# A change to a kernel

A Trainium2 kernel in Tile. Each change is traced through the code before it is run; then its result is given, and at the end why.

## The inputs

From the reference program:

~~~python
kernel_name = 'mk_gnn_preln_d1_gnn_r8_06bf6d'
_drawn_inputs = setup_inputs
def setup_inputs(seed: int=0):
    np.random.seed(seed)
    _w = jnp.asarray
    def _rec_inputs():
        import jax
        import jax.numpy as jnp
        _gk = jax.random.key(seed)
        x = -0.0003713 + 1 * jax.random.normal(jax.random.fold_in(_gk, 1), (12500, 256), jnp.float32)
        _s = jax.random.randint(jax.random.fold_in(_gk, 2), (100000,), 0, 12500, jnp.int32)
        _d = jax.random.randint(jax.random.fold_in(_gk, 3), (100000,), 0, 12500, jnp.int32)
        _loop = jnp.arange(12500, dtype=jnp.int32)
        src = jnp.concatenate([_s, _d, _loop])
        dst = jnp.concatenate([_d, _s, _loop])
        _o = jnp.argsort(dst, stable=True)
        src = src[_o]
        dst = dst[_o]
        edge_type_8 = jax.random.randint(jax.random.fold_in(_gk, 12), (212500,), 0, 8, jnp.int32)
        return (x, src, dst, edge_type_8)
    x, src, dst, edge_type_8 = _rec_inputs()
    def _L0_gnn_setup():
        import jax, jax.numpy as jnp
        import numpy as np
        N_NODES = 6250
        N_EDGES = 100000
        IN_FEAT = 256
        OUT_FEAT = 256
        NUM_RELS = 8
        ALPHA = 0.5
        key = jax.random.key(seed)
        k1, k2, k3, k4, k5, k6 = jax.random.split(key, 6)
        x = jax.random.normal(k1, (N_NODES, IN_FEAT), dtype=jnp.float32)
        edge_index = jax.random.randint(k2, (2, N_EDGES), 0, N_NODES, dtype=jnp.int64)
        edge_type = jax.random.randint(k3, (N_EDGES,), 0, NUM_RELS, dtype=jnp.int64)
        gain = float(np.sqrt(2.0))
        lim_w = gain * float(np.sqrt(6.0 / (IN_FEAT + OUT_FEAT)))
        weight = jax.random.uniform(k4, (NUM_RELS, IN_FEAT, OUT_FEAT), dtype=jnp.float32, minval=-lim_w, maxval=lim_w)
        loop_weight = jax.random.uniform(k5, (IN_FEAT, OUT_FEAT), dtype=jnp.float32, minval=-lim_w, maxval=lim_w)
        h_bias = jnp.zeros((OUT_FEAT,), dtype=jnp.float32)
        return {'edge_index': edge_index, 'x': x, 'edge_type': edge_type, 'weight': weight, 'h_bias': h_bias, 'loop_weight': loop_weight}
    _L0_gnn_all = _L0_gnn_setup()
    _L0_gnn_in = {k: v for k, v in _L0_gnn_all.items() if k in ('weight', 'h_bias', 'loop_weight')}
    del _L0_gnn_all
    return {'x': x, 'src': src, 'dst': dst, 'edge_type_8': edge_type_8, 'L0_gnn_weight': _L0_gnn_in['weight'], 'L0_gnn_h_bias': _L0_gnn_in['h_bias'], 'L0_gnn_loop_weight': _L0_gnn_in['loop_weight']}
def setup_inputs(seed=0):
    import zlib
    import numpy as np
    out = dict(_drawn_inputs(seed))
    spreads = {'L0_gnn_h_bias': (0.0, 0.31)}
    factors = {}
    for name, (base, spread) in spreads.items():
        noise = np.random.default_rng([zlib.crc32(name.encode()), seed]).standard_normal(out[name].shape)
        drawn = base * np.exp(spread * noise) if base else spread * noise
        out[name] = jnp.asarray(drawn.astype(out[name].dtype))
    for name, factor in factors.items():
        out[name] = (out[name] * factor).astype(out[name].dtype)
    return out
~~~

## The kernel

This version passes the check below. Parts that the changes do not touch are left out, as marked.

~~~python
import dataclasses
from contextlib import ExitStack
import concourse.bass as bass
import concourse.tile as tile
from concourse import mybir
from concourse.masks import make_identity, make_lower_triangular
from concourse._compat import with_exitstack
F32 = mybir.dt.float32
BF16 = mybir.dt.bfloat16
U8 = mybir.dt.uint8
I32 = mybir.dt.int32
AF = mybir.ActivationFunctionType
ALU = mybir.AluOpType
AX = mybir.AxisListType
PSUM = bass.MemoryType.PSUM
DRAM = bass.MemoryType.DRAM
SYNC_DEP = mybir.DependencyInfo(mybir.DependencyClass.Sync, mybir.DependencyReason.DATA)
DVE = mybir.EngineType.DVE
SP = mybir.EngineType.SP
ACT = mybir.EngineType.Activation
P = 128
EPS = 1e-5
ALPHA = 0.5
# ... lines 24 to 30 stand in the diff
SHIFT = 6
LASTS = 22
PLACES = 32
TURNS = 256
NEAR = 8
WIN = 22
TAPER = 2
REACH = ((0, 13), (5, 17))
GROUP = 128
SLOTS = 6
CLEARED = 3
RING = GROUP * SLOTS
MSGS = 66
AHEAD = 64
STARTED = 24
STEEP = 2
NARROW = 170
SLOPE = 5
NEXT = 24
CLOSE = 8
SINGLE = 26
FETCH = 4
SOURCES = 32
# ... lines 54 to 60 stand in the diff
LEAD = 4
PAIR = 2
LAG = 1
BANKS = 4
DELAY = 6
REST = 3
SOON = 8
BATCH = 4
SHARED = 3
# ... lines 70 to 79 stand in the diff
OVERDUE = 24
REGS = 16
class Plan:
    def __init__(self, N, E):
        U = PAIR * P
        first = RAW * U
        self.NU = NU = -(-E // U) if E <= first else RAW + -(-(E - first) // EDGES)
        self.EU = E - (NU - 1) * U if E <= first else E - first - (NU - RAW - 1) * EDGES
        self.NB = NB = 1 + -(-max(0, NU - RAW) // P)
        self.NT = NU * PAIR - (1 if self.EU <= P else 0)
        self.rate = N / E * EDGES
        s = 6.5 * (E / 4) ** 0.5 + EDGES
        lines = [(U, 0), (EDGES, first - RAW * EDGES)]
        last = (1.05 * EDGES, 1.05 * (first - RAW * EDGES) - 0.05 * E - 0.8 * EDGES + s)
        self.low = [(a * N / E, (b - s) * N / E) for a, b in [*lines, last]]
# ... lines 95 to 99 left out
        self.NG = len(self.starts)
        self.last = [
            min([NU - 1, *(int((e + 2 - b) / a) + 1 for a, b in self.low)]) for e in self.ends]
        self.last[-1] = NU - 1
# ... lines 104 to 106 left out
        self.blocks = [
            [k for k in range(1, NB)
             if max(a * (RAW + P * (k - 1)) + b for a, b in self.low) <= e + NEAR
             and max(a * min(NU - 1, RAW + P * k - 1) + b for a, b in self.high) + WIN + LASTS + 2 >= s]
            for s, e in zip(self.starts[::XG], self.starts[XG::XG] + [N])]
        self.typed = min([q for q, b in enumerate(self.blocks) if b], default=len(self.blocks))
        assert XG * self.typed >= SLOTS
def general_path(tc, x, src, dst, etype, bias, out, h32, w, wl, ident):
    nc = tc.nc
    N, D = x.shape
    E = src.shape[0]
    KC = D // P
    R = w.shape[2] // D
    with tc.tile_pool(name="gd", bufs=1, space=DRAM) as gd, \
            tc.tile_pool(name="gc", bufs=1) as gc, \
            tc.tile_pool(name="gs", bufs=1) as gs, \
            tc.tile_pool(name="gp", bufs=1, space=PSUM) as gp:
        hx = gd.tile([N * R, D], F32, name="hx")
        acc = gd.tile([N + P, D], F32, name="gacc")
        before = gc.tile([P, P], F32, name="before")
        make_lower_triangular(nc, before, val=1.0, diag=False)
# ... lines 128 to 131 left out
        nc.sync.dma_start(
            bias_bc, bass.AP(tensor=bias.tensor, offset=bias.offset, ap=[[0, P], [1, D]]))
        def at(a, start, n):
            return a[start : start + n] if isinstance(start, int) else a[bass.ds(start, n)]
        def nodes(d0, n):
            hr = gs.tile([P, D], F32, name="g_hr")
            nc.sync.dma_start(hr[:n], at(h32, d0, n))
            xr = gs.tile([P, D], F32, name="g_xr")
            nc.sync.dma_start(xr[:n], at(x, d0, n))
            pt = gp.tile([P, KC, P], F32, name="g_pt")
            for c in range(KC):
                nc.tensor.transpose(pt[:, c, :n], hr[:n, c * P : (c + 1) * P], ident[:n, :n])
            ht = gs.tile([P, KC, P], F32, name="g_ht")
            nc.vector.tensor_copy(ht[:, :, :n], pt[:, :, :n])
            ph = gp.tile([P, D], F32, name="g_ph")
            for c in range(KC):
                nc.tensor.matmul(ph[:n], ht[:, c, :n], wl[:, c, :], start=(c == 0), stop=(c == KC - 1))
            nc.vector.tensor_add(xr[:n], xr[:n], ph[:n])
            nc.vector.tensor_add(xr[:n], xr[:n], bias_bc[:n])
            nc.sync.dma_start(at(acc, d0, n), xr[:n])
            hs = gs.tile([P, R, D], F32, name="g_hs")
            for r in range(R):
                pr = gp.tile([P, D], F32, name="g_pr")
                for c in range(KC):
                    nc.tensor.matmul(
                        pr[:n], ht[:, c, :n], w[:, c, r * D : (r + 1) * D],
                        start=(c == 0), stop=(c == KC - 1))
                nc.vector.tensor_copy(hs[:n, r, :], pr[:n])
            nc.sync.dma_start(
                at(hx.rearrange("(n r) d -> n r d", r=R), d0, n), hs[:n])
        def edges(e0, n):
            column = [[1, n], [1, 1]]
            c = {}
            for name, a in (("s", src), ("d", dst), ("t", etype)):
                i = gs.tile([P, 1], I32, name=f"g_{name}")
                nc.sync.dma_start(i[:n], at(a, e0, n).rearrange("(p q) -> p q", q=1))
# ... lines 168 to 183 left out
            of = gs.tile([P, 1], I32, name="g_of")
# ... lines 185 to 187 left out
            nc.gpsimd.indirect_dma_start(
                out=m[:n], out_offset=None, in_=hx[:, :],
                in_offset=bass.IndirectOffsetOnAxis(ap=of[:n, 0:1], axis=0))
# ... lines 191 to 205 left out
def kernel_body(
    ctx: ExitStack,
    tc: tile.TileContext,
    x: bass.AP,
    src: bass.AP,
    dst: bass.AP,
    etype: bass.AP,
    weight: bass.AP,
    bias: bass.AP,
    loop_weight: bass.AP,
    out: bass.AP,
):
    nc = tc.nc
    N, D = x.shape
    E = src.shape[0]
    R = weight.shape[0]
    KC = D // P
# ... lines 223 to 225 left out
    assert KC * R * WIN <= 512
    plan = Plan(N, E)
    NT = plan.NT
    U = PAIR * P
    NU = plan.NU
# ... lines 231 to 234 left out
    assert RAW <= P and RAW % REGS == 0 and WIDE - U < 1 << SB and SPAN < N and P % TURN == 0 and BEFORE + EDGES < WIDE
# ... lines 236 to 240 left out
    const = ctx.enter_context(tc.tile_pool(name="const", bufs=1))
    ident = const.tile([P, P], F32, name="ident")
    eps = const.tile([P, 1], F32, name="eps")
    ones = const.tile([P, 1], F32, name="ones")
    w = const.tile([P, KC, R * D], F32, name="w")
    wl = const.tile([P, KC, D], F32, name="wl")
    low = const.tile([P, NB], F32, name="low")
    high = const.tile([P, NB], F32, name="high")
    counts = const.tile([P, NB], F32, name="counts")
    line = const.tile([P, XG * GROUP], F32, name="line")
    ones_b = const.tile([P, P], BF16, name="ones_b")
    zero = const.tile([P, 1], F32, name="zero")
    unused = const.tile([P, D], F32, name="unused")
    steps = const.tile([P, 1], F32, name="steps")
    most = const.tile([P, 1], F32, name="most")
    limit = const.tile([P, 1], F32, name="limit")
    taper = const.tile([P, 2 * PAIR], F32, name="taper")
    flag = const.tile([1, 1], I32, name="flag")
    NK = -(-(N + plan.skew) // RING)
    wraps = const.tile([P, NK], F32, name="wraps")
    def row_of(u):
        return (0, u) if u < RAW else (1 + (u - RAW) // P, (u - RAW) % P)
    NARROWED = max(0, (row_of(NU - 1)[1] + 1 - TAPER) // PAIR * PAIR)
# ... lines 264 to 266 left out
    def place_of(t):
        u, i = divmod(t, PAIR)
        half = 0 if PAIR * u + 1 == NT else PAIR - 1 - i
        b, row = row_of(u)
        return b, half, row
    with ExitStack() as main:
        ring = main.enter_context(tc.tile_pool(name="ringp", bufs=1))
        acc = ring.tile([P, KC, R, RING + 2 * WIN], F32, name="acc")
        ep = main.enter_context(tc.tile_pool(name="ep", bufs=1))
        rowp = main.enter_context(tc.tile_pool(name="rowp", bufs=ROWS))
        idx = main.enter_context(tc.tile_pool(name="idx", bufs=2))
        cols = main.enter_context(tc.tile_pool(name="cols", bufs=2))
        small = main.enter_context(tc.tile_pool(name="small", bufs=4))
        msgs = main.enter_context(tc.tile_pool(name="msgs", bufs=MSGS // PAIR))
        ohs = main.enter_context(tc.tile_pool(name="ohs", bufs=2 + LEAD // QUAD))
        early = main.enter_context(tc.tile_pool(name="early", bufs=1))
        marks = main.enter_context(tc.tile_pool(name="marks", bufs=1))
        selves = main.enter_context(tc.tile_pool(name="selves", bufs=SLOTS + 1))
        types = main.enter_context(tc.tile_pool(name="types", bufs=2))
        ps_e = main.enter_context(tc.tile_pool(name="ps_e", bufs=1, space=PSUM))
        banks = [ps_e.tile([P, 512], F32, name=f"ps{i}") for i in range(BANKS)]
        ps_c = main.enter_context(tc.tile_pool(name="ps_c", bufs=1, space=PSUM))
        fixed = ps_c.tile([P, 512], F32, name="fixed")
        iota_f = fixed[:, :C]
        packed = fixed[:, C : C + WIDE].bitcast(I32)
        assert C + WIDE <= 512
        ps_d = main.enter_context(tc.tile_pool(name="ps_d", bufs=1, space=PSUM))
        pt = ps_d.tile([P, 512], F32, name="pt")
        ps_o = main.enter_context(tc.tile_pool(name="ps_o", bufs=1, space=PSUM))
# ... lines 296 to 302 stand in the diff
        landings = [tc.alloc_semaphore(f"landed{i}") for i in range(LANDINGS)]
        landed = {}
        state = {"h32": None}
        runs = {}
        def in_run(kind, i, last):
            name, count = runs.get(kind, (None, 0))
            key = f"{kind}{count}"
            if last:
                if name is not None:
                    tc.declare_fence(i.ins, group=key)
                runs[kind] = (None, count + 1)
            else:
                tc.no_tile_sem_insts.add(i.ins.name)
                tc.add_to_no_dep_group(key, i.ins)
                runs[kind] = (key, count)
            return i
        def load_indices(b):
            nat = {name: ep.tile([P, WIDE + 1], I32, name=f"nat_{name}") for name in "std"}
            if b == 0:
                for name, a in (("s", src), ("d", dst), ("t", etype)):
                    nc.sync.dma_start(nat[name][:, :U], bass.AP(
                        tensor=a.tensor, offset=a.offset, ap=[[U, P], [1, U]]))
                return nat
            rows_ = min(P, NU - RAW - (b - 1) * P)
            first = RAW * U + (b - 1) * P * EDGES
            begins = [first + r * EDGES - BEFORE for r in range(rows_)]
            full = sum(e + WIDE + 1 <= E for e in begins)
            spans = [first + k * SPAN for k in range(-(-rows_ // TURN))]
            nat["spans"] = small.tile([P, 2], I32, name="spans")
# ... lines 332 to 336 left out
            for name, a, more in (("s", src, 0), ("d", dst, 1), ("t", etype, 0)):
                if full:
                    nc.sync.dma_start(nat[name][:full, : WIDE + more], bass.AP(
                        tensor=a.tensor, offset=a.offset + begins[0],
                        ap=[[EDGES, full], [1, WIDE + more]]))
                for r in range(full, rows_):
# ... lines 343 to 347 left out
            for k, e in enumerate(spans):
                n = min(TURN, rows_ - k * TURN)
                both = 2 if e + SPAN < E else 1
                queue.dma_start(nat["spans"][k * TURN : k * TURN + n, :both], bass.AP(
                    tensor=dst.tensor, offset=dst.offset + e, ap=[[0, n], [SPAN, both]]))
            return nat
        def turned(got, cols, to):
            def turn():
                for i in range(PAIR):
                    half = slice(i * P, (i + 1) * P)
                    in_run("turns", nc.tensor.transpose(
                        pt[:, half], got[cols][:, half], ident), i == PAIR - 1)
            return [lambda: shared(
                turn, [(2, lambda: nc.vector.tensor_copy(to(), pt[:, :U]))], wait=SETTLE)]
        def work_tile(got, name, tag, dtype=F32):
            got[name] = ep.tile(
                [P, U if tag == 3 else WIDE], dtype, tag=f"work{tag}", name=name)
# ... lines 365 to 367 left out
        def kept_sources(b, got):
            def keep():
                single[b] = idx.tile([P, P], I32, name="single")
# ... lines 371 to 373 left out
        def compacted(got, bit, bits, n):
            def step(k):
                m = work_tile(got, "moves", 5, I32)[:, :n]
# ... lines 377 to 381 left out
        def sources(b, got):
            if b == 0:
                def copy():
                    nc.vector.tensor_copy(work_tile(got, "sf", 2)[:, :U], got["s"][:, :U])
                return [copy, *turned(
                    got, "sf", lambda: gidx.setdefault(b, idx.tile([P, U], I32, name="gidx")))]
# ... lines 388 to 390 left out
            def spans():
                got["from_"] = small.tile([P, 1], F32, name="from_")
                nc.vector.tensor_tensor(got["from_"], got["spans"][:, 0:1], steps, op=ALU.add)
# ... lines 394 to 396 left out
                nc.vector.tensor_scalar(
                    got["kept"], got["kept"], most, limit if b == NB - 1 else float(U),
                    op0=ALU.add, op1=ALU.min)
# ... lines 400 to 408 left out
            def codes():
                nc.vector.scalar_tensor_tensor(
                    got["code"], got["code"], float(R), got["t"][:, :WIDE], op0=ALU.mult, op1=ALU.add)
            def packs():
                nc.vector.scalar_tensor_tensor(
                    packed, got["s"][:, :WIDE], float(1 << (TB + SB)), got["code"],
                    op0=ALU.mult, op1=ALU.add)
            def unpacks():
                nc.vector.tensor_single_scalar(
                    work_tile(got, "from", 5, I32)[:, :U], packed[:, :U], TB + SB,
                    op=ALU.logical_shift_right)
                nc.vector.tensor_scalar(
                    work_tile(got, "sf", 2)[:, :U], got["from"][:, :U], 0.0, float(N - 1),
                    op0=ALU.max, op1=ALU.min)
                nc.vector.tensor_single_scalar(
                    work_tile(got, "rest", 3, I32)[:, :U], packed[:, :U], (1 << (TB + SB)) - 1,
                    op=ALU.bitwise_and)
            return [rises, spans, stays, shifts, codes, packs, *compacted(got, TB, SB, WIDE), unpacks,
                    *turned(got, "sf", lambda: gidx.setdefault(b, idx.tile([P, U], I32, name="gidx"))),
                    *kept_sources(b, got)]
        def last_edges(b, got):
# ... lines 430 to 443 left out
            def codes():
                nc.vector.scalar_tensor_tensor(
                    core(got, "rise"), core(got, "rise"), -2.0 * R, core(got, "t"),
                    op0=ALU.mult, op1=ALU.add)
            def packs():
                nc.vector.scalar_tensor_tensor(
                    packed[:, :EDGES], core(got, "rise"), 1.0, got["end"][:, :EDGES],
                    op0=ALU.add, op1=ALU.mult)
            def number():
                got["ends"] = small.tile([P, 1], F32, name="number")
                nc.vector.tensor_reduce(got["ends"], got["end"][:, :EDGES], AX.X, ALU.add)
                stops[b] = small.tile([P, 1], F32, name="ends")
                nc.vector.tensor_tensor(stops[b], firsts[b], got["ends"], op=ALU.add)
            def kept():
                nc.vector.tensor_single_scalar(
                    work_tile(got, "kinds", 5, I32)[:, :LASTS], packed[:, :LASTS], 2 * R - 1,
                    op=ALU.bitwise_and)
                loops[b] = small.tile([P, 2, PLACES + LASTS], BF16, name="loops")
                nc.vector.memset(loops[b][:, 0, LASTS:PLACES], 0.0)
                nc.vector.scalar_tensor_tensor(
                    loops[b][:, 0, :LASTS], line[:, :LASTS], got["ends"], got["kinds"][:, :LASTS],
                    op0=ALU.is_lt, op1=ALU.mult)
            def begins():
                at = small.tile([P, LASTS], I32, name="at")
                nc.vector.tensor_scalar(
                    at, line[:, :LASTS], firsts[b], float(plan.skew), op0=ALU.add, op1=ALU.add)
                nc.vector.tensor_single_scalar(at, at, TURNS - 1, op=ALU.bitwise_and)
# ... lines 471 to 476 stand in the diff
            halves = [(slice(i * P, (i + 1) * P), o, n)
                      for i, (o, n) in enumerate(REACH if b < NB - 1 or b else ((0, WIN), (0, WIN)))]
            tapered = b == NB - 1 and b > 0
            def bases():
                if b == 0:
                    got["first"] = got["d"][:, 0:1]
                else:
                    up = small.tile([P, 1], I32, name="up")
                    nc.vector.tensor_single_scalar(
                        up, got["rest"][:, 0:1], TB, op=ALU.logical_shift_right)
                    got["first"] = small.tile([P, 1], F32, name="first")
                    nc.vector.tensor_tensor(got["first"], up, got["from_"], op=ALU.add)
# ... lines 489 to 492 left out
            def plain():
                nc.vector.tensor_scalar(
                    work_tile(got, "col", 2)[:, :U], got["d"][:, :U], got["base"], None,
# ... lines 496 to 506 left out
            def plain_typed():
                nc.vector.scalar_tensor_tensor(
                    got["col"][:, :U], got["col"][:, :U], float(R), got["t"][:, :U],
                    op0=ALU.mult, op1=ALU.add)
            def plain_final():
                for h, o, _ in halves:
                    nc.vector.scalar_tensor_tensor(
                        got["col"][:, h], got["col"][:, h], float(1 - R * o), got["there"][:, h],
                        op0=ALU.add, op1=ALU.mult)
            def plain_sum():
                nc.vector.memset(counts[:, b : b + 1], 0.0)
                nc.vector.tensor_reduce(
                    counts[:RAW, b : b + 1], got["there"][:RAW, :U], AX.X, ALU.add)
            def offs():
                off = small.tile([P, 1], F32, name="off")
                nc.vector.tensor_tensor(off, got["from_"], got["base"], op=ALU.subtract)
                got["add"] = small.tile([P, PAIR], F32, name="add")
                for i, (_, o, _) in enumerate(halves):
                    nc.vector.tensor_scalar(
                        got["add"][:, i : i + 1], off, float(R),
                        taper[:, i : i + 1] if tapered else float(1 - R * o),
                        op0=ALU.mult, op1=ALU.add)
            def fits():
                fit = got["fit"] = small.tile([P, 1], F32, name="fit")
                nc.vector.tensor_reduce(fit, core(got, "stay"), AX.X, ALU.add)
                nc.vector.tensor_scalar(
                    fit, fit, got["ends"], float(EDGES), op0=ALU.add, op1=ALU.is_equal)
# ... lines 534 to 539 left out
                for i, least, greatest in (
                        (0, 0, WIN), (1, -NEAR, WIN), (2, 0, WIDE - U), (3, 0, WIDE - U)):
# ... lines 542 to 545 left out
            def there():
                nc.vector.tensor_scalar(
                    work_tile(got, "there", 1)[:, :U], line[:, :U], got["kept"], None, op0=ALU.is_lt)
            def moved():
                work_tile(got, "col", 2)
                for i, (h, _, _) in enumerate(halves):
                    nc.vector.tensor_scalar(
                        got["col"][:, h], got["rest"][:, h], got["add"][:, i : i + 1], 0.0,
                        op0=ALU.add, op1=ALU.max)
            def to():
                for i, (h, _, n) in enumerate(halves):
                    nc.vector.scalar_tensor_tensor(
                        got["there"][:, h], got["col"][:, h],
                        taper[:, PAIR + i : PAIR + i + 1] if tapered else float(n * R),
                        got["there"][:, h],
                        op0=ALU.is_le, op1=ALU.mult)
            def final():
                nc.vector.tensor_tensor(
                    got["col"][:, :U], got["col"][:, :U], got["there"][:, :U], op=ALU.mult)
# ... lines 565 to 615 left out
        def shared(first, then, ready=lambda: True, wait=0):
# ... lines 617 to 621 left out
            jobs.append((first, list(then), ready, done["tile"] + wait, done["step"]))
        def advance(t):
            if active:
                at, f, _ = active[0]
# ... lines 626 to 662 left out
        def moments(rows_, n, then, begun=None):
            if not bunch:
                bunch.append(small.tile([P, 2 * BATCH, 6], F32, name="stats") if begun is None else begun)
# ... lines 666 to 669 left out
            for row in rows_:
# ... lines 671 to 673 left out
                bunch.append(([row], n, None))
            bunch.append(([], n, then))
        def moments_by_scalar(stats, rows_, first):
            n = len(rows_)
            slots = stats[:, first : first + n, :]
            nc.vector.memset(slots, 0.0)
            for k, row in enumerate(rows_):
                nc.scalar.activation(
                    unused, row, AF.Identity, scale=1.0 / D, accum_out=slots[:, k, 1:2])
            for k, row in enumerate(rows_):
# ... lines 684 to 687 left out
        def close():
# ... lines 689 to 692 left out
            rows_ = [(row, n) for r, n, _ in parts for row in r]
            k = len(rows_)
            halves = stats[:, :k, :].rearrange("p k (h c) -> p k h c", h=2)
            both = small.tile([P, 2 * BATCH, 3], F32, name="both")
            nc.vector.tensor_tensor(both[:, :k, :], halves[:, :, 0, :], halves[:, :, 1, :], op=ALU.add)
# ... lines 698 to 702 left out
            nc.vector.tensor_tensor(spread[:, :k], spread[:, :k], both[:, :k, 2], op=ALU.add)
# ... lines 704 to 706 left out
            def after():
# ... lines 708 to 710 left out
                for j, (row, n) in enumerate(rows_):
                    nc.scalar.activation(
                        row, row, AF.Relu, bias=shift[:n, j : j + 1], scale=rstd[:n, j : j + 1])
                for _, _, then in parts:
                    if then is not None:
# ... lines 716 to 718 left out
        def load_rows(i):
            if i < len(pieces):
                _, k, n = pieces[i]
                j = i % STAGED - ROWS
                if j < 0:
                    xts[i] = rowp.tile([P, XG, D], F32, tag="rows", name="xt")
                else:
                    xts[i] = w.rearrange("p c (a k d) -> p (c a) k d", k=XG, d=D)[:, j, :, :]
                nc.sync.dma_start(xts[i][:n, :k, :], rows_of(x, i))
        def norm_rows(i):
            d, k, n = pieces[i]
            xt = xts.pop(i)
# ... lines 731 to 735 left out
        def room(t):
            both = msgs.tile([P, PAIR, D], F32, name="msg")
            for i in range(PAIR):
                msg[t + i] = both[:, i, :]
        def single_rows(t):
            return (t % SINGLE == SINGLE - 1 and t + 2 * NEAR < NT
                    and state["h32"] is not None and t // QUAD * QUAD >= state["h32"] + LATE + AHEAD)
        def begin_fetch(t):
            if t not in msg:
                room(t - t % PAIR)
            fetched[t] = len(fetched)
            for k, r in enumerate(range(0, P, SOURCES)):
                engine = SP if k in BY_SP else ACT
                fetches[engine].append((
                    done["tile"] + HOLD,
                    lambda r=r, engine=engine: load_sources(t, r, engine)))
        def gather(t):
            if t % PAIR == 0 and t not in msg:
                room(t)
            if t % QUAD:
                kind[t] = kind[t - 1]
            else:
                kind[t] = "h" if state["h32"] is not None and t >= state["h32"] + LATE else "x"
            table = {"h": h32, "x": x}[kind[t]]
            b, i, u = place_of(t)
            if single_rows(t) and t not in fetched and t - done["tile"] >= FAR:
                begin_fetch(t)
# ... lines 763 to 771 stand in the diff
                tc.no_tile_sem_insts.add(i.ins.name)
                tc.add_to_no_dep_group(f"landed{t}", i.ins)
            if "unit" in latest:
                tc.add_manual_dep(
                    i.ins, latest["unit"], SYNC_DEP, reason="no faster than the sums")
        def goal(t):
            lead = max(NEXT, AHEAD - max(0, t - NARROW) // SLOPE)
            lead = min(lead, max(CLOSE, (NT - t) // SLOPE))
            return min(t + lead + 1, STARTED + STEEP * (t // PAIR * PAIR))
        def load_sources(t, r0, engine):
            b, _, u = place_of(t)
            _, vals = nc.values_load_multi_w_load_instructions(
                single[b][u : u + 1, r0 : r0 + SOURCES], engines=[engine],
                min_val=0, max_val=(N - 1) * D * 4,
                skip_runtime_bounds_check_because="clamped to the table where they are computed")
            queue = {SP: nc.sync, ACT: nc.scalar}[engine]
            k = fetched[t]
            def fetch_row(i, v):
                j = queue.dma_start(
                    msg[t][r0 + i : r0 + i + 1, :].bitcast(U8), h32_bytes[:, bass.ds(v, D * 4)])
                j.then_inc(counters[k % COUNTERS], 16)
                tc.no_tile_sem_insts.add(j.ins.name)
                tc.add_to_no_dep_group(f"rows{t}", j.ins)
                if i == 0 and k >= COUNTERS:
                    tc.add_manual_dep(
                        j.ins, summed[k - COUNTERS], SYNC_DEP, reason="counter is at rest")
            for i, v in reversed(list(enumerate(vals))):
                fetches[engine].insert(0, (0, lambda i=i, v=v: fetch_row(i, v)))
        def fetch(n):
            for list_ in fetches.values():
                for _ in range(n):
                    if list_ and list_[0][0] <= done["tile"]:
                        list_.pop(0)[1]()
        def onehots(t):
            n = min(QUAD, NT - t)
            o = ohs.tile([P, QUAD // PAIR, PAIR, C], F32, tag="oh", name="oh")
# ... lines 808 to 810 left out
            for v, i in ((n // PAIR, PAIR), (1, n % PAIR)):
                if v and i:
                    of = col[b].rearrange("p (i u) -> p u i", i=PAIR)[:, u + k : u + k + v, :i]
                    j = nc.vector.tensor_tensor(
                        o[:, k : k + v, :i, :width],
                        iota_f[:, :width].unsqueeze(1).unsqueeze(1).to_broadcast([P, v, i, width]),
                        of.unsqueeze(3).to_broadcast([P, v, i, width]), op=ALU.is_equal)
                    k += v
            for i in range(n):
                oh[t + i] = o[:, i // PAIR, place_of(t + i)[1], :]
                made[t + i] = j.ins.name
        def load_offsets(u0):
            n = min(REGS, NU - u0)
            b, q = row_of(u0)
            _, vals = nc.values_load_multi_w_load_instructions(
                place[b][0:1, q : q + n], engines=[DVE], min_val=0, max_val=RING - 1,
                skip_runtime_bounds_check_because="clamped to the ring where it is computed")
            for i, v in enumerate(vals):
                offsets[u0 + i] = v
        def edge_sums(t):
            m, o = msg.pop(t), oh.pop(t)
            if t % PAIR == 0:
                bank = banks[t // PAIR % BANKS]
                sums["ps"] = bank[:, : KC * R * WIN].rearrange("p (c k) -> p c k", c=KC)
            ps = sums["ps"]
            i = t % PAIR
            b, half, _ = place_of(t)
            first, width = (R * n for n in reach_of(t))
            end = t == NT - 1 or i == PAIR - 1
            free = added.get(t // PAIR - BANKS)
            if i == 0 and free is not None and latest["pe"] is not None:
                tc.add_manual_dep(latest["pe"], free.name, SYNC_DEP, reason="bank is free")
            if i == 0 and latest["pe"] is not None:
                tc.add_manual_dep(latest["pe"], made[t], SYNC_DEP, reason="one-hots are made")
            if t in fetched:
                k = fetched[t]
                j = nc.tensor.wait_ge(counters[k % COUNTERS], 16 * P * (k // COUNTERS + 1))
                tc.declare_fence(j.ins, group=f"rows{t}")
            for c in range(KC):
                j = nc.tensor.matmul(
                    ps[:, c, first : first + width], m[:, c * P : (c + 1) * P], o[:, :width],
                    start=(i == 0 and c == 0), stop=(end and c == KC - 1), skip_group_check=True)
                if t in landed and c == 0:
                    n = landed[t]
                    j.wait_op(landings[n % LANDINGS], 16 * (n // LANDINGS + 1), "sem-ge")
                    tc.declare_no_dep(
                        j.ins, group=f"landed{t}", reason="waits for the landing by count")
                    tc.declare_fence(j.ins, group=f"landed{t}")
                else:
                    in_run("sums", j, end and c == KC - 1)
            latest["pe"] = j.ins
            if end:
                latest["unit"] = j.ins.name
            if t in fetched:
                summed[fetched[t]] = j.ins.name
            return ps
        sums = {}
        latest, made = {"pe": None}, {}
        order = RING + WIN
        def add_sums(u, ps):
            empty = []
            for g in range(1, plan.NG):
                if plan.first[g] == u:
                    while plan.first[g] and (g, "slot") not in zeroed:
                        advance(None)
                    empty += [zeroed.pop(k) for k in [k for k in zeroed if k[0] == g]]
            a = acc[:, :, :, bass.ds(offsets.pop(u), WIN)]
            a = dataclasses.replace(a, dep_tracking_offset=order)
            ps = ps.rearrange("p c (d r) -> p c r d", r=R)
            i = nc.vector.tensor_tensor(a, a, ps, op=ALU.add)
            added[u] = i.ins
            for j in empty:
                tc.add_manual_dep(i.ins, j.name, SYNC_DEP, reason="columns are empty")
        def slot(g):
            return (plan.starts[g] + plan.skew) % RING, plan.ends[g] - plan.starts[g]
        def clear(g):
            s0, n = slot(g)
            a = acc[:, :, :, s0 : s0 + n].rearrange("p c r d -> p (c r) d")
            i = nc.scalar.activation(a, zero.unsqueeze(2).to_broadcast([P, KC * R, n]), AF.Copy)
            zeroed[g, "slot"] = i.ins
        def turn_nodes(g, pool):
            n = plan.ends[g] - plan.starts[g]
            pst = pt[:, : KC * P].rearrange("p (c d) -> p c d", c=KC)
            def turn():
                rows_ = got["h", g // XG][:, g % XG, :]
                for c in range(KC):
                    in_run("turns", nc.tensor.transpose(
                        pst[:, c, :n], rows_[:n, c * P : (c + 1) * P], ident[:n, :n]), c == KC - 1)
            def keep():
                got["self", g] = pool.tile([P, KC, GROUP], F32, name="self_t")
                nc.vector.tensor_copy(got["self", g][:, :, :n], pst[:, :, :n])
            return turn, keep, pst
        def begin(g):
            s0, n = slot(g)
            q = g // XG
            o = plan.starts[g] - plan.starts[XG * q]
            turn, keep, pst = turn_nodes(g, selves)
            def own(r):
                of = typed[q][:, o : o + n].unsqueeze(1).to_broadcast([P, KC, n])
                i = nc.vector.scalar_tensor_tensor(
                    acc[:, :, r, s0 : s0 + n], of, float(r + 1), pst[:, :, :n],
                    op0=ALU.is_equal, op1=ALU.mult)
                in_run("own", i, r == R - 1)
                if r == R - 1:
                    zeroed[g, "slot"] = i.ins
            def write():
                for r in range(R):
# ... lines 918 to 924 stand in the diff
                m = marks.tile([P, 2, XG * GROUP], BF16, tag=f"mark{k}", name="mark")
                for i, edge in enumerate((firsts[b], stops[b])):
                    in_run("marks", nc.vector.tensor_scalar(
                        m[:, i, :], line, edge, float(-plan.starts[XG * q]),
                        op0=ALU.subtract, op1=ALU.is_ge), b == plan.blocks[q][-1] and i == 1)
                marked[q].append((b, m))
        def find_types(q):
            def find():
                parts = [(b, m, i) for b, m in marked.pop(q) for i in range(2)]
                for b, m, i in parts:
                    in_run("types", nc.tensor.matmul(
                        pt[: PLACES + LASTS], loops[b][:, i, :], m[:, i, :],
                        start=(b, m, i) == parts[0], stop=(b, m, i) == parts[-1]),
                        (b, m, i) == parts[-1])
            def kinds_of():
                of = marks.tile([P, 2, XG * GROUP], BF16, tag="mark0", name="of")
                nc.vector.tensor_tensor(
                    of[:LASTS, 0, :].rearrange("p (h n) -> p h n", n=TURNS),
                    pt[PLACES : PLACES + LASTS, :].rearrange("p (h n) -> p h n", n=TURNS),
                    line[PLACES : PLACES + LASTS, :TURNS].unsqueeze(1).to_broadcast(
                        [LASTS, XG * GROUP // TURNS, TURNS]), op=ALU.is_equal)
                nc.vector.tensor_tensor(
                    of[:LASTS, 1, :], of[:LASTS, 0, :], pt[:LASTS, :], op=ALU.mult)
                marked[q] = of[:LASTS, 1, :]
            shared(find, [(2, kinds_of)])
            def spread():
                nc.tensor.matmul(pt, ones_b[:LASTS], marked.pop(q), start=True, stop=True)
            def types_of():
                typed[q] = types.tile([P, XG * GROUP], BF16, name="types")
# ... lines 954 to 956 left out
        def shorts(q):
            return int(plan.ends[XG * q] - plan.starts[XG * q] < P)
        def load_groups(name, table, q):
            if XG * q >= plan.NG:
                return
            groups = list(range(XG * q, min(plan.NG, XG * (q + 1))))
            rows_ = got[name, q] = rowp.tile([P, XG, D], F32, tag="rows", name=f"{name}r")
            short = shorts(q)
            for g in groups[:short]:
                n = plan.ends[g] - plan.starts[g]
                nc.sync.dma_start(rows_[:n, g % XG, :], table[plan.starts[g] : plan.ends[g]])
            if groups[short:]:
                nc.sync.dma_start(
                    rows_[:, short : len(groups), :],
                    table[plan.starts[groups[short]] : plan.ends[groups[-1]]].rearrange(
                        "(k p) d -> p k d", p=P))
        def group_ahead(g):
            q, k = divmod(g, XG)
# ... lines 975 to 978 left out
            work = []
            if g == 0:
                work.append((0.0, lambda: load(0)))
            if q < plan.typed:
                def turned_nodes():
                    turn, keep, _ = turn_nodes(g, early)
                    shared(turn, [(2, keep)])
                work.append((0.4, turned_nodes))
            if k == XG - 2:
                work.append((0.0, lambda: load(q + 1)))
            return work
        def wrap(g):
            i = nc.vector.tensor_add(
# ... lines 992 to 997 stand in the diff
            first_dep = [True]
            final = plan.NG - 1 if plan.NG > SLOTS + 1 else None
            def biased(g):
                q, k = divmod(g, XG)
                n = plan.ends[g] - plan.starts[g]
                rows_ = got["x", q]
                nc.vector.tensor_add(rows_[:n, k, :], rows_[:n, k, :], outs[g % 2][:n, 1, :])
# ... lines 1005 to 1010 stand in the diff
                        advance(None)
                    lhs, rhs = got["self", g][:, c, :n], wl[:, c, :]
                else:
                    lhs, rhs = acc[:, c, r, s0 : s0 + n], w[:, c, r * D : (r + 1) * D]
                i = nc.tensor.matmul(got["out", g][:n], lhs, rhs, start=(r == R and c == 0),
                                     stop=(r == R - 1 and c == KC - 1))
                latest["pe"] = in_run(
                    "loops" if r == R else "products", i, r >= R - 1 and c == KC - 1).ins
                if (r, c) == (R, 0) and g < 2:
                    tc.add_manual_dep(i.ins, done["bias"], SYNC_DEP, reason="one engine at a time")
                if r < R and first_dep[0]:
# ... lines 1022 to 1033 stand in the diff
                    to, of = out[first : d0 + n].rearrange("(k p) d -> p k d", p=P), rows_[:, shorts(q) :, :]
                    stores.append((done["tile"] + STORE, lambda: nc.sync.dma_start(to, of)))
                b = g + SLOTS
                q, k = divmod(b, XG)
                if b < plan.NG:
                    if q < plan.typed:
                        clear(b)
# ... lines 1041 to 1047 stand in the diff
                    if k == XG - 1:
                        find_types(q + 1)
            def last():
                done["late"].append((done["tile"] + REST, finish))
            work = []
            for r in [R, *range(R)] if g != final else range(R):
                for c in range(KC):
# ... lines 1055 to 1066 stand in the diff
            make_identity(nc, ident)
            iota_i = marks.tile([P, XG * GROUP], I32, tag="mark0", name="iota_i")
            nc.gpsimd.iota(iota_i, pattern=[[1, XG * GROUP]], base=0, channel_multiplier=0)
            tid = small.tile([P, NB], I32, name="tid")
            nc.gpsimd.iota(tid[:, 0:1], pattern=[[0, 1]], base=0, channel_multiplier=1)
            nc.gpsimd.iota(tid[:, 1:], pattern=[[P, NB - 1]], base=RAW, channel_multiplier=1)
            for k in range(NK):
                nc.gpsimd.memset(wraps[:, k : k + 1], (k + 1) * RING - plan.skew - 0.5)
            nc.vector.memset(eps, EPS)
            nc.vector.memset(ones, 1.0)
# ... lines 1077 to 1085 stand in the diff
                whole = small.tile([P, NB], I32, name="whole")
                f = small.tile([P, NB], F32, name="bound_f")
                nc.vector.tensor_scalar(f, tid, *lines[0], op0=ALU.mult, op1=ALU.add)
                for a, b in lines[1:]:
                    other = small.tile([P, NB], F32, name="bound_o")
                    nc.vector.tensor_scalar(other, tid, a, b, op0=ALU.mult, op1=ALU.add)
                    nc.vector.tensor_max(f, f, other)
                nc.vector.tensor_scalar(
                    whole, f, 0.0, float(max(0, N - WIN)), op0=ALU.max, op1=ALU.min)
                nc.vector.tensor_copy(bound, whole)
            after = []
# ... lines 1097 to 1099 left out
            turn = small.tile([P, 1], I32, name="turn")
            nc.vector.tensor_single_scalar(turn, tid[:, 0:1], TURN - 1, op=ALU.bitwise_and)
            for column, a, b in ((steps, EDGES - U, -BEFORE), (most, -U, SPAN)):
                nc.vector.tensor_scalar(
                    column, turn, float(a), float(b), op0=ALU.mult, op1=ALU.add)
            nc.vector.tensor_scalar(
                limit, tid[:, 0:1], float(row_of(NU - 1)[1]), float(-P if NT % PAIR else 0),
                op0=ALU.is_equal, op1=ALU.mult)
            nc.vector.tensor_scalar(limit, limit, float(U), None, op0=ALU.add)
# ... lines 1109 to 1111 left out
            for i, (o, n) in enumerate(REACH):
                for k, a, b in ((i, o, 1 - R * o), (PAIR + i, WIN - n, R * n)):
                    nc.vector.tensor_scalar(
                        taper[:, k : k + 1], wide, float(a), float(b), op0=ALU.mult, op1=ALU.add)
            nc.vector.tensor_copy(line, iota_i)
            nc.vector.tensor_copy(iota_f, line[:, 1 : C + 1])
            after.pop(0)()
# ... lines 1119 to 1123 left out
            after.pop(0)()
# ... lines 1125 to 1127 left out
            for g in range(min(CLEARED, plan.NG)):
                clear(g)
            background += [(4 * (g - CLEARED), lambda g=g: clear(g))
                           for g in range(CLEARED, min(SLOTS, plan.NG))]
            def load_weights():
                bias_in = got["bias"] = rowp.tile([P, XG, D], F32, tag="rows", name="biasr")[:, 0, :]
                nc.sync.dma_start(
                    bias_in, bass.AP(tensor=bias.tensor, offset=bias.offset, ap=[[0, P], [1, D]]))
                for c in range(KC):
# ... lines 1137 to 1140 left out
            def scale_weights():
                for o in outs:
                    i = nc.vector.tensor_copy(o[:, 1, :], got["bias"])
                done["bias"] = i.ins.name
                for c in range(KC):
# ... lines 1146 to 1148 left out
            def norms_end(t):
                state["h32"] = t + AHEAD
                load_weights()
                background.append((t + 6, scale_weights))
                background.sort(key=lambda a: a[0])
            def blocks_ahead(t):
                for b in range(1, NB):
                    if t == max(0, PAIR * (RAW + P * (b - 1)) - PREP):
                        for k, f in enumerate(prepare(b) if b > 1 else ahead):
                            if b > 1 or k:
                                background.append((t + ((LOADED if b > 1 else EARLY) + k if k else 0), f))
# ... lines 1160 to 1163 left out
            def batch(t, n=BATCH):
                done["scaled"] = t + n
                ts = raw(t, n)
                if ts:
                    moments([msg[i] for i in ts], P, None, begun.pop(t, None))
# ... lines 1169 to 1186 left out
            late = done["late"]
# ... lines 1188 to 1196 left out
            for t in range(NT):
# ... lines 1198 to 1257 left out
                if t % PAIR == PAIR - 1 or t == NT - 1:
                    waiting.append((t // PAIR, ps))
                while waiting and (len(waiting) > LAG or t >= NT - SOON * PAIR):
                    u, ps = waiting.pop(0)
                    add_sums(u, ps)
                    while (next_group < plan.NG and plan.last[next_group] <= u
# ... lines 1264 to 1276 left out
                        work = [] if g else group_ahead(0)
# ... lines 1278 to 1302 left out
def kernel(**inputs):
# ... lines 1304 to 1310 left out
    for name in _INS:
        a = _np.ascontiguousarray(inputs[name])
        arrays[f"in_{name}_dram"] = a
        args.append(nc.dram_tensor(f"in_{name}_dram", a.shape, _mybir.dt.from_np(a.dtype), kind="ExternalInput").ap())
    shape = tuple(inputs["x"].shape)
    args.append(nc.dram_tensor("out_0_dram", shape, _mybir.dt.float32, kind="ExternalOutput").ap())
# ... lines 1317 to 1320 left out
~~~

## The check

Each version is built for the chip and then run in the instruction-level simulator with its race detector on. The run must end, and the outputs must be finite and agree with the reference within bounds. A version can fail by a data race, a semaphore race, a deadlock, NaN or inf, wrong values, a read of memory that it has not written, or a refusal by the build. The simulator fills memory that was never written with NaN and refuses most reads of bytes that still belong to an earlier tile. Tile gives a tile its slot at its first write; tiles of one tag take their slots in the order in which the code first writes them, while other ready work may be reordered; a deadlock over slots is found when the kernel is built.

## Change 1, to the kernel above

~~~diff
--- before.py
+++ after.py
@@ -24,7 +24,7 @@
 XG = 4
 EDGES = 271
 TURN = 16
-RAW = 112
+RAW = 80
 SPAN = TURN * EDGES
 BEFORE = 6
 WIDE = 312
@@ -54,7 +54,7 @@
 BY_SP = (0, 2)
 HOLD = 8
 FAR = 40
-STORE = 24
+STORE = 44
 COUNTERS = 4
 LANDINGS = 68
 QUAD = 4
@@ -70,10 +70,10 @@
 ROWS = 6
 STAGED = 10
 FIRST = 4
-LATE = 8
+LATE = -4
 PREP = 232
 LOADED = 20
-EARLY = 44
+EARLY = 30
 SETTLE = 4
 ROOM = 5
 SHARE = 1.15
@@ -296,7 +296,7 @@
         outs = [ps_o.tile([P, 2, D], F32, name=f"po{i}") for i in range(2)]
         msg, oh, offsets, kind = {}, {}, {}, {}
         firsts, stops, loops, marked, typed, gidx, col = {}, {}, {}, {}, {}, {}, {}
-        added, zeroed = {}, {}
+        added, zeroed, listed, finished = {}, {}, set(), set()
         single, fetches, stores = {}, {SP: [], ACT: []}, []
         counters = [tc.alloc_semaphore(f"rows{i}") for i in range(COUNTERS)]
         fetched, summed = {}, {}
@@ -471,6 +471,7 @@
                 nc.vector.tensor_copy(loops[b][:, 0, PLACES:], at)
                 nc.vector.tensor_scalar(
                     loops[b][:, 1, :], loops[b][:, 0, :], -1.0, None, op0=ALU.mult)
+                listed.add(b)
             return [selves_, ends, moves, codes, packs, number,
                     *compacted(got, TB + 1, (EDGES - 1).bit_length(), EDGES), kept, begins]
         def columns(b, got):
@@ -763,9 +764,10 @@
             if t in fetched:
                 return
             at = i * P + u
+            of = direct[:, i : i + 1] if t < PAIR else gidx[b][:, at : at + 1]
             i = nc.gpsimd.indirect_dma_start(
                 out=msg[t], out_offset=None, in_=table[:, :],
-                in_offset=bass.IndirectOffsetOnAxis(ap=gidx[b][:, at : at + 1], axis=0))
+                in_offset=bass.IndirectOffsetOnAxis(ap=of, axis=0))
             if kind[t] == "h":
                 n = landed[t] = len(landed)
                 i.then_inc(landings[n % LANDINGS], 16)
@@ -918,7 +920,7 @@
                     writes.append((g, 0.42, lambda r=r: own(r)))
             shared(turn, [(2, write), (2, keep)], lambda: q in typed)
         def mark(q):
-            while any(b not in loops for b in plan.blocks[q]):
+            while any(b not in listed for b in plan.blocks[q]):
                 step()
             marked[q] = []
             for k, b in enumerate(plan.blocks[q]):
@@ -992,6 +994,8 @@
                 acc[:, :, :, 0:WIN], acc[:, :, :, 0:WIN], acc[:, :, :, RING : RING + WIN])
             tc.add_manual_dep(i.ins, added[plan.last[g]].name, SYNC_DEP, reason="sums complete")
             nc.vector.memset(acc[:, :, :, RING : RING + WIN], 0.0)
+        def behind(i):
+            tc.add_manual_dep(i.ins, latest["unit"], SYNC_DEP, reason="behind the last edges")
         def group_work(g):
             d0 = plan.starts[g]
             s0, n = slot(g)
@@ -1005,6 +1009,8 @@
             def product(r, c, g=g):
                 n = plan.ends[g] - plan.starts[g]
                 if (r, c) == (R, 0):
+                    while g == final and final - 2 not in finished:
+                        late.pop(0)[1]()
                     got["out", g] = outs[g % 2][:, 0, :]
                 if r == R:
                     while ("self", g) not in got:
@@ -1022,12 +1028,16 @@
                     first_dep[0] = False
                     tc.add_manual_dep(i.ins, added[plan.last[g]].name, SYNC_DEP, reason="sums complete")
             def finish():
+                finished.add(g)
                 q, k = divmod(g, XG)
                 rows_ = got["x", q]
                 if g != final:
                     biased(g)
                 nc.vector.tensor_add(rows_[:n, k, :], rows_[:n, k, :], got["out", g][:n])
-                if XG * (q + 2) >= plan.NG or n < P:
+                if final is not None and g in (final - 2, final - 1):
+                    stores.append((NT, lambda: behind(
+                        nc.sync.dma_start(out[d0 : d0 + n], rows_[:n, k, :]))))
+                elif XG * (q + 2) >= plan.NG or n < P:
                     nc.sync.dma_start(out[d0 : d0 + n], rows_[:n, k, :])
                 elif k == XG - 1:
                     first = plan.starts[XG * q + shorts(q)]
@@ -1041,7 +1051,7 @@
                     else:
                         begin(b)
                 if q + 1 >= plan.typed and XG * (q + 1) < plan.NG:
-                    if k == XG // 4:
+                    if k == max(XG // 4, SLOTS - XG * q):
                         load_groups("h", h32, q + 1)
                     if k == XG - 2:
                         mark(q + 1)
@@ -1055,12 +1065,14 @@
                     work.append((0.55, lambda r=r, c=c: product(r, c)))
             work.append((0.0, last))
             if final is not None and g == final - 1:
+                work = [(0.55, lambda c=c: product(R, c, final)) for c in range(KC)] + work
                 work.append((0.0, lambda: biased(final)))
-                for c in range(KC):
-                    work.append((0.55, lambda c=c: product(R, c, final)))
             return work
         with tc.manual_schedule():
             load = prepare(0)
+            direct = const.tile([P, PAIR], I32, name="direct")
+            with nc.allow_non_contiguous_dma(reason="one unit's indices, a column a tile"):
+                nc.scalar.dma_start(direct, src[:U].rearrange("(i p) -> p i", p=P))
             load[0]()
             for i in range(STAGED):
                 load_rows(i)
@@ -1077,9 +1089,11 @@
             nc.vector.memset(ones_b, 1.0)
             nc.vector.memset(zero, 0.0)
             head = len(sources(0, {}))
+            for t in range(PAIR):
+                gather(t)
             for f in load[1 : 1 + head]:
                 f()
-            for t in range(min(STARTED, NT)):
+            for t in range(PAIR, min(STARTED, NT)):
                 gather(t)
             gathered = min(STARTED, NT)
             for bound, lines in ((low, plan.low), (high, plan.high)):
~~~

### Trace

1. Diff inventory, in order.
   - RAW goes from 112 to 80, which alters Plan, row_of and the block bounds.
   - STORE goes from 24 to 44, LATE from 8 to -4 and EARLY from 44 to 30. These alter emission times and the x/h32 choice.
   - `listed` and `finished` are new Python sets; `listed.add(b)` is called at the end of `begins`.
   - `gather` takes offsets from `direct` for t < 2.
   - `mark` waits on `listed`.
   - `behind` adds a manual dependency on `latest["unit"]`.
   - `product` drains `late` before the final group takes its PSUM bank.
   - `finish` defers the stores of groups final-2 and final-1 through `stores`.
   - The load point of the "h" rows becomes `max(XG // 4, SLOTS - XG * q)`.
   - The final group's self products move to the front of group final-1's work.
   - `direct` is a const tile [128, 2] I32, loaded by an ACT-issued DMA. The gathers of tiles 0 and 1 come earlier.

2. RAW = 80 by numbers.
   - 80 % 16 = 0 and 80 <= 128, so the assert on RAW holds.
   - first = 20480. The remaining 192020 edges over 271 give 709 units, so NU = 789, EU = 152, NT = 1578 and NB = 7. The old value gave NB = 7 too, so the const tiles with NB columns keep their size.
   - For `typed`, block 1 starts at u = 80, where the low lines give about 15.06*80 - 104 = 1101. That exceeds 980 + 8 and is below 1492 + 8, so typed = 2 and XG * 2 = 8 >= SLOTS = 6. The assert passes.

3. With typed = 2, are group 8's "h" rows loaded? The first `finish` has b = 6, so q = 1 and k = 2. The old test k == 1 would have missed it. The new value is max(1, 6 - 4) = 2, which hits. `mark(2)` follows in the same call, `find_types(2)` runs at b = 7 and `begin(8)` at b = 8. The order is complete.

4. Does `listed` close a gap? `loops[b]` is bound in `kept`, while `begins` still has to fill columns from PLACES on and row 1. Waiting for `listed` is the stricter test. The body of `step` is left out. Block 1 preparation starts at max(0, 160 - 232) = 0, so its jobs are already queued when `mark(2)` asks for them.

5. Does `direct` name the same edges as gidx? In gidx[0], column i*128 + u, row p, holds src[u*256 + i*128 + p]. For u = 0 this is src[i*128 + p]. The rearrange "(i p) -> p i" puts exactly that in direct[p, i]. `place_of(0)` gives half 1 and `place_of(1)` half 0, and `direct[:, i : i + 1]` uses the same i. The conditional expression does not evaluate `gidx[b]` for t < 2, so its absence does no harm. The DMA writes all 256 values before the gathers, an ordinary tracked dependency. The tile costs 8 bytes of data per partition.

6. LATE = -4. `kind` is fixed per quad when the gather is traced, and h32 is chosen only once `state["h32"]` is set, so the h32 writers have been traced by then. The filter `raw` is left out. Landing counters: 68 semaphores against 66 message tiles, so a reuse needs the slot that the earlier matmul frees.

7. Final group's self products moved up. outs[final % 2] was last used by final-2. The loop `while g == final and final - 2 not in finished: late.pop(0)[1]()` emits that finish, with its DVE read, before the matmul is traced. The list cannot be empty there if final-2's `last` has run, since `last` appends the finish and the finish records itself. The accumulation group of `final` stays open in one bank while final-1 accumulates in the other. The bias half shares the bank, but the Trainium skill's PSUM page says a first matmul clears the written bits of the bank and not its data, so the bias survives. `biased(final)` still comes before the final sum.

8. Deferred stores: which values does the lambda hold when it runs? The new lines are `stores.append((NT, lambda: behind(nc.sync.dma_start(out[d0 : d0 + n], rows_[:n, k, :]))))`. Here `d0` and `n` belong to `group_work(g)` and stay fixed, and `rows_` is assigned once in `finish`. But `k` is a local of `finish`, and a few lines later the same function runs `b = g + SLOTS` and `q, k = divmod(b, XG)`. The lambda captures the variable, not its value, and it only runs after it has been appended and `finish` has moved on. So k is (g + 6) % 4 = (g + 2) % 4 instead of g % 4. The neighbouring deferred store is immune because it computes `to, of` first and captures those.

9. Concrete groups. 12500 = 97*128 + 84, so with a short first group NG is 98 or 99 depending on the skew (those lines are left out).
   - NG = 98: final = 97. Group 95 (k = 3) stores rows_[:, 1, :], which is group 93's result. Group 96 (k = 0) stores rows_[:, 2, :] of the q = 24 tile.
   - NG = 99: group 96 (k = 0) stores index 2, which is group 98's rows. Group 97 (k = 1) stores index 3 of the q = 24 tile.

10. Were those places written? `load_groups` for q = 24 writes `rows_[:, short : len(groups), :]`, with len(groups) = 2 for NG = 98 or 3 for NG = 99. So index 2 or 3 is never written in that tile. `biased` and `finish` write only the indices of real groups. The tile comes from rowp with tag "rows", whose six slots have been reused many times, so those bytes still hold an earlier tile's data. The store of final-1 reads them, and the simulator refuses such a read.

11. Could the lambda run before k is rebound? It is only appended inside `finish`, and nothing printed between the append and the divmod pops `stores`. The flush of entries timed NT is left out. If it never ran, output rows would stay unwritten, which is no better.

12. Weighing. Hunks 2 to 7 hold on the printed lines. The late-bound `k` is certain on every schedule. It gives a wrong row block for final-2, seen only when the outputs are compared, and a read of an unwritten index for final-1, which stops the run earlier. The forecast is a refused read of bytes that still belong to an earlier tile, with wrong values as second choice should NG leave that index filled.

Verdict before the run: it reads memory that it has not written, or goes out of bounds (chance of passing: 4 in 100).

### Result

The version read memory that it had not written, or went out of bounds.

~~~text
RuntimeError: Attempt to read data for sbuf tensor xr_37835 (id: 1885) accessed memory that's potentially conflicting with
  - xr_32026 (line 965, id: 1670)
~~~

## Trying a fix

Steps 8 to 10 found it: xr_37835 is the "x" tile of q = 24, read at an index that `load_groups` never filled, where xr_32026's bytes remain. A default argument can freeze `k` at the append; no other printed deferred lambda captures a name rebound later.

~~~diff
--- before.py
+++ after.py
@@ -1036,5 +1036,5 @@
                 nc.vector.tensor_add(rows_[:n, k, :], rows_[:n, k, :], got["out", g][:n])
                 if final is not None and g in (final - 2, final - 1):
-                    stores.append((NT, lambda: behind(
+                    stores.append((NT, lambda k=k: behind(
                         nc.sync.dma_start(out[d0 : d0 + n], rows_[:n, k, :]))))
                 elif XG * (q + 2) >= plan.NG or n < P:
~~~

The default is evaluated at the append, before `divmod(b, XG)` rebinds `k`, so each deferred store reads the index that its own `finish` wrote; `d0`, `n` and `rows_` do not change. No tile, byte or semaphore is added. What remains is a fault that the refused read hid: the flush of the entries timed NT is left out, and so is most of the code around LATE. The other hunks hold on the printed lines, so a pass is likely. Chance of passing: 88 in 100.

The patched version passed the check.

The pass confirms that freezing `k` at the append cures the fault; the patched version was not run on a chip. It adds no order and gives up no overlap or part of the change. The message names two tensors and no group: "the "x" tile of q = 24" is likely, from the group counts, which rest on left-out lines. The printed lines show no other place to mend. The change's other hunks, tested only together, are not proven singly.

## Why change 1 failed

By Python's scoping rule, so from the code, a lambda looks up a captured name when it is called, while a default argument is evaluated when the lambda is made. Before the change these groups' stores were issued at once, ahead of `q, k = divmod(b, XG)`, and the one deferred store captured `to` and `of`, built beforehand. A chip would be harmed: the failing code sends stale or foreign rows to `out` (not run).

The trace in hindsight. The forecast was right. Step 8 decided it, and steps 9 and 10 follow: (95 + 6) % 4 = 1, (96 + 6) % 4 = 2 and (97 + 6) % 4 = 3 recount correctly. The result bears on step 11's doubt: a read was refused, which fits a deferred store that did run. The wrong rows of group final-2, named in step 9, are absent from the patched version, which agrees with the reference. The choice between 98 and 99 groups stays open, and both lead to an unfilled index. Step 4 rested on the left-out body of `step`, step 6 on the left-out `raw` and on the unprinted call of `norms_end`, and step 11 on the left-out flush of `stores`.

To carry over. When a change turns an immediate call into a deferred lambda, check every captured name for a rebinding, in the function that owns it, before the lambda runs. Where the name is an index, compute the value it would then have and compare it with what was written into that tile.
